# A change to a kernel

A Trainium2 kernel in raw Bass. Each change is traced through the code before it is run; then its result is given, and at the end why.

## The inputs

From the reference program:

~~~python
kernel_name = 'mk_vit_tower_postln_d2_tok_img256_r4_fbe535'
~~~

The reference program's inputs, by name, type and shape:

~~~text
x: float32 [4, 64, 56, 56]
L0_tok_W1: float32 [576, 64]
L0_tok_b1: float32 [64]
L0_tok_W2: float32 [64, 576]
L0_tok_b2: float32 [576]
L0_tok_W3: float32 [576, 64]
L0_tok_b3: float32 [64]
L0_attn_norm1_g: float32 [64]
L0_attn_norm1_b: float32 [64]
L0_attn_conv_w: float32 [64, 1, 3]
L0_attn_conv_b: float32 [64]
L0_attn_in_proj_w: float32 [256, 64]
L0_attn_ssm_conv_w: float32 [128, 1, 4]
L0_attn_ssm_conv_b: float32 [128]
L0_attn_x_proj_w: float32 [68, 128]
L0_attn_dt_proj_w: float32 [128, 4]
L0_attn_dt_proj_b: float32 [128]
L0_attn_A_log: float32 [128, 32]
L0_attn_Dp: float32 [128]
L0_attn_out_proj_w: float32 [64, 128]
L0_attn_norm2_g: float32 [64]
L0_attn_norm2_b: float32 [64]
L0_attn_mlp_w1: float32 [256, 64]
L0_attn_mlp_b1: float32 [256]
L0_attn_mlp_w2: float32 [64, 256]
L0_attn_mlp_b2: float32 [64]
L0_ffn_W1: float32 [64, 256]
L0_ffn_b1: float32 [256]
L0_ffn_Wg: float32 [256, 8]
L0_ffn_bg: float32 [8]
L0_ffn_Wd: float32 [8, 256, 64]
L0_ffn_bd: float32 [8, 64]
L1_attn_W_qkv: float32 [64, 192]
L1_attn_b_qkv: float32 [192]
L1_ffn_attention_mask: float32 [8, 1, 1, 1024]
L1_ffn_wr: float32 [64, 1]
L1_ffn_br: float32 [1]
L1_ffn_w1: float32 [64, 256]
L1_ffn_b1: float32 [256]
L1_ffn_w2: float32 [256, 64]
L1_ffn_b2: float32 [64]
~~~

## The kernel

This version passes the check below. Parts that the changes do not touch are left out, as marked.

~~~python
from contextlib import ExitStack
import concourse.bass as bass
import numpy as np
from concourse import mybir
ALU = mybir.AluOpType
ACT = mybir.ActivationFunctionType
F32 = mybir.dt.float32
BF16 = mybir.dt.bfloat16
U32 = mybir.dt.uint32
AX_X = mybir.AxisListType.X
B, C, IMG = 4, 64, 56
L = IMG * IMG
T = B * L
ROWS = 8
CH = ROWS * IMG
NJ = L // CH
PW = IMG + 2
E, N_STATE, DT_RANK = 128, 32, 4
# ... lines 19 to 21 left out
EPS = 1e-5
LEAD = 2
def pairs(eng):
    with eng.Fori(0, 2) as half:
        with eng.Fori(0, NJ) as j:
            yield half * NJ + j, half, j
class Done:
    def __init__(self, sem, lead=LEAD):
        self.sem, self.lead = sem, lead
    def start(self, eng):
        eng.sem_inc(self.sem, self.lead)
    def wait(self, eng, n):
# ... lines 34 to 39 stand in the diff
    def at(self, iteration):
        self.base, self.k = iteration * self.per, 0
    def __call__(self, ins):
        ins.then_inc(self.sem, 1)
        self.k += 1
        assert self.k <= self.per
        self.eng.wait_ge(self.sem, self.base + self.k)
class Place:
    def __init__(self, nc, stage, ctx, sems):
        self.nc, self.stage, self.ctx, self.sems = nc, stage, ctx, sems
    def sb(self, name, shape, dt=F32):
        return self.ctx.enter_context(self.nc.sbuf_tensor(f"sb_{self.stage}_{name}", shape, dt))
    def bank(self, name, dt=F32):
        return self.ctx.enter_context(self.nc.psum_tensor(f"{self.stage}_{name}", [128, 512], dt))
    def sem(self, name):
        self.sems.append(self.nc.alloc_semaphore(name=f"{self.stage}_{name}"))
        return self.sems[-1]
# ... lines 57 to 79 left out
def tokenize(nc, sems, A):
    NT, RING = 5, 4
    STEPS = B * NT
    with ExitStack() as ctx:
# ... lines 84 to 94 left out
        w_in, cleared = m.sem("w_in"), m.sem("cleared")
# ... lines 96 to 106 left out
        def _(sp):
# ... lines 108 to 115 left out
            with sp.Fori(0, NJ) as j:
                for b in range(B):
                    prods.wait_free(sp, j * STEPS + (b * NT + NT - 1))
                    base = j * (ROWS * PW)
                    for tile, lo, off, ln in ((left, 0, 0, 580), (left, 64, 1, 579),
                                              (right, 0, 2, 578), (right, 64, PW + 2, 520)):
                        sp.dma_start(tile[lo:lo + 64, b, 0:ln],
                                     A["xpad"][b][:, bass.ds(base + off, ln)]).then_inc(patches_in[b], 16)
        @block.tensor
        def _(pe):
# ... lines 126 to 128 left out
            pe.wait_ge(cleared, 1)
# ... lines 130 to 156 left out
        def _(act):
# ... lines 158 to 161 left out
            act.wait_ge(cleared, 1)
            def relu(j, b):
# ... lines 164 to 168 left out
                act.activation(h1[0:C, b % 2, :], psH[b % 2][0:C, 0:CH], ACT.Relu, bias=b1[:]).then_inc(hidden.sem, 1)
            def finish(j, b):
                out_mm.wait(act, j * STEPS + (b * NT + NT - 1))
                act.wait_ge(h0_out[b], j * 16)
                act.activation(h0[:, b, :], psO[b % 2][0:C, 0:CH], ACT.Identity, bias=b3[:]).then_inc(h0_done.sem, 1)
            with act.Fori(0, NJ) as j:
                relu(j, 0)
                for q in range(STEPS):
# ... lines 177 to 180 left out
                    act.activation(gate[0:r, q % RING, :], psS[q % RING][0:r, 0:CH], ACT.Sigmoid,
                                   bias=b2[0:r, k:k + 1]).then_inc(gates.sem, 1)
# ... lines 183 to 188 left out
        def _(dve):
            prods.start(dve)
            dve.memset(h1[C:128, :, :], 0.0).then_inc(cleared, 1)
            with dve.Fori(0, NJ) as j:
                for q in range(STEPS):
# ... lines 194 to 199 left out
                    dve.tensor_tensor(gated[0:r, q % RING, :].rearrange("c (r w) -> c r w", w=IMG), patch(b, k),
                                      gate[0:r, q % RING, :].rearrange("c (r w) -> c r w", w=IMG),
                                      ALU.mult).then_inc(prods.sem, 1)
# ... lines 203 to 210 left out
NCH = 392
UNITS = 4
def layer_norm(nc, sems, A, name, src, dst, affine=None, pad=0, router=False):
    with ExitStack() as ctx:
# ... lines 215 to 217 left out
        x, sq, y, ln, rstd, nrm = (m.sb(n, [128, UNITS, NCH]) for n in ("x", "sq", "y", "ln", "rstd", "nrm"))
        ps_cen = [m.bank(f"ps_cen{u}") for u in range(UNITS)]
        ps_var = [m.bank(f"ps_var{u}") for u in range(UNITS)]
        w_in, ready, padded = m.sem("w_in"), m.sem("ready"), m.sem("padded")
        x_in = [m.sem(f"x_in{u}") for u in range(UNITS)]
        y_out = [m.sem(f"y_out{u}") for u in range(UNITS)]
        cen_mm, var_mm, squares, lns = (m.done(n, UNITS) for n in ("cen_mm", "var_mm", "squares", "lns"))
        wr, br, w_row = m.sb("wr", [128, 128]), m.sb("br", [2, 1]), m.sb("w_row", [2, UNITS, NCH])
        w_mm, w_read = m.done("w_mm", UNITS), m.done("w_read", UNITS)
        w_out = [m.sem(f"w_out{u}") for u in range(UNITS)] if router else None
        rstds, nrms, y_done = (m.done(n, UNITS) for n in ("rstds", "nrms", "y_done"))
        block = ctx.enter_context(nc.Block())
# ... lines 230 to 238 stand in the diff
        @block.sync
        def _(sp):
            sp.dma_start(center[:], A["c_center"]).then_inc(w_in, 16)
            sp.dma_start(mean[:], A["c_mean"]).then_inc(w_in, 16)
            sp.dma_start(eps[:], A["c_eps"]).then_inc(w_in, 16)
            if affine is not None:
                for i, a in enumerate(affine):
                    for s in range(2):
                        sp.dma_start(gb[C * s:C * s + C, i:i + 1], A[a]).then_inc(w_in, 16)
            if router:
                sp.dma_start(wr[:], A["wr"]).then_inc(w_in, 16)
                sp.dma_start(br[:], A["br"]).then_inc(w_in, 16)
            for k, u in units(sp):
                cen_mm.wait_free(sp, k * UNITS + u)
                for s in range(2):
                    sp.dma_start(x[C * s:C * s + C, u, :], A[src][:, columns(k, u, s, L, 0)]).then_inc(x_in[u], 16)
        @block.tensor
        def _(pe):
            cen_mm.start(pe)
# ... lines 258 to 275 stand in the diff
        @block.scalar
        def _(act):
            for d in (squares, lns, rstds):
# ... lines 279 to 296 stand in the diff
        @block.vector
        def _(dve):
            nrms.start(dve)
            y_done.start(dve)
            w_read.start(dve)
# ... lines 302 to 309 stand in the diff
                    if affine is None:
                        dve.wait_ge(y_out[u], k * 32)
                        if router:
                            w_mm.wait_free(dve, k * UNITS + u)
# ... lines 314 to 326 stand in the diff
                                      ALU.add).then_inc(y_done.sem, 1)
        @block.gpsimd
        def _(pool):
            if pad:
                pool.wait_ge(ready, 1)
                for b in range(B):
                    for at in (b * span, b * span + pad + L):
                        pool.dma_start(A[dst][:, at:at + pad], zero[:, 0:pad],).then_inc(padded, 16)
                pool.wait_ge(padded, 16 * 2 * B)
            for k, u in units(pool):
                (nrms if affine is None else y_done).wait(pool, k * UNITS + u)
                if router:
                    w_read.wait(pool, k * UNITS + u)
                for s in range(2):
                    pool.dma_start(A[dst][:, columns(k, u, s, span, pad)], y[C * s:C * s + C, u, :]).then_inc(y_out[u], 16)
                if router:
                    for s in range(2):
                        pool.dma_start(A["w"][:, columns(k, u, s, L, 0)], w_row[s:s + 1, u, :]).then_inc(w_out[u], 16)
            for u in range(UNITS):
                if router:
                    pool.wait_ge(w_out[u], 32 * ITER)
                pool.wait_ge(y_out[u], 32 * ITER)
U_ROW, B_ROW, C_ROW, SZ_ROW, DTP_ROW = range(5)
def in_projection(nc, sems, A):
    with ExitStack() as ctx:
        m = Place(nc, "inp", ctx, sems)
        cw, cb = m.sb("cw", [C, 3]), m.sb("cb", [C, 1])
        w_in_proj = m.sb("w_in_proj", [C, 2 * E])
        sw, sbias = m.sb("sw", [E, 4]), m.sb("sbias", [E, 1])
        w_b, w_c = m.sb("w_b", [E, 128]), m.sb("w_c", [E, 128])
        w_dtr, w_dt, dt_b = m.sb("w_dtr", [E, DT_RANK]), m.sb("w_dt", [DT_RANK, E]), m.sb("dt_b", [E, 1])
        win = m.sb("win", [C, B, CH + 2])
        hc = m.sb("hc", [C, B, CH])
        xin = m.sb("xin", [E, B, CH + 3])
        cacc = m.sb("cacc", [E, B, CH])
        res, dtr = m.sb("res", [E, B, 5, CH]), m.sb("dtr", [DT_RANK, B, CH])
        ps_x = [m.bank(f"ps_x{p}") for p in range(2)]
        ps_z = [m.bank(f"ps_z{p}") for p in range(2)]
        ps_b, ps_c, ps_r, ps_d = m.bank("ps_b"), m.bank("ps_c"), m.bank("ps_r"), m.bank("ps_d")
        w_in = m.sem("w_in")
        win_in = [m.sem(f"win_in{b}") for b in range(B)]
        out = [m.sem(f"out{b}") for b in range(B)]
        hc_done, xz_mm, x_read, u_done = (m.done(n, B) for n in ("hc_done", "xz_mm", "x_read", "u_done"))
# ... lines 370 to 376 stand in the diff
                   (w_dt, "dt_proj_w"), (dt_b, "dt_proj_b")]
        NW = 16 * len(weights)
        @block.sync
        def _(sp):
            for t, a in weights:
                sp.dma_start(t[:], A[a]).then_inc(w_in, 16)
            with sp.Fori(0, NJ) as j:
                for b in range(B):
                    hc_done.wait_free(sp, j * B + b)
                    sp.dma_start(win[:, b, :],
                                 A["hn"][:, bass.ds(j * CH + b * (L + 4) + 1, CH + 2)]).then_inc(win_in[b], 16)
        @block.vector
        def _(dve):
            for d in (hc_done, x_read, conv_done):
                d.start(dve)
            dve.memset(xin[:, :, CH:CH + 3], 0.0).then_inc(cleared, 1)
# ... lines 393 to 480 stand in the diff
                for b in range(B):
                    dt_done.wait(pool, j * B + b)
                    pool.dma_start(A["mamba"][:, :, bass.ds(j * CH + b * L, CH)], res[:, b, :, :]).then_inc(out[b], 16)
            for b in range(B):
                pool.wait_ge(out[b], 16 * NJ)
def step_sizes(nc, sems, A):
    with ExitStack() as ctx:
        m = Place(nc, "dts", ctx, sems)
# ... lines 489 to 502 stand in the diff
        def _(sp):
            with sp.Fori(0, ITER) as k:
                for i in range(NU):
                    cols = bass.ds(k * (NU * CH) + i * CH, CH)
                    vals.wait_free(sp, k * NU + i)
                    for t, row in ((x, DTP_ROW), (u, U_ROW)):
                        sp.dma_start(t[:, i, :], A["mamba"][:, row, cols]).then_inc(x_in[i], 16)
        @block.scalar
        def _(act):
# ... lines 512 to 570 stand in the diff
                for i in range(NU):
                    all_done.wait(pool, k * NU + i)
                    pool.dma_start(A["dt_parts"][:, :, :, bass.ds(k * (NU * CH) + i * CH, CH)].rearrange("e v i t -> e (v i) t"),
                                   parts[:, i, :, :, :].rearrange("e v i t -> e (v i) t")).then_inc(out[i], 16)
            for i in range(NU):
                pool.wait_ge(out[i], 16 * ITER)
def selective_scan(nc, sems, A):
    G = E // DT_RANK
    RING = 8
    Y_LAG, SCAN_LAG = 6, 1
    order_of = [8 * (i % 4) + i // 4 for i in range(G)]
    with ExitStack() as ctx:
# ... lines 583 to 585 left out
        a_neg, dp = m.sb("a_neg", [128, G]), m.sb("dp", [E, 1])
        dtq, duq = m.sb("dtq", [96, 2, 4, CH], BF16), m.sb("duq", [96, 2, 4, CH], BF16)
        mid = m.sb("mid", [E, 2, DTP_ROW, CH])
# ... lines 589 to 593 left out
        y1, yz = m.sb("y1", [E, 2, CH]), m.sb("yz", [E, 2, CH])
# ... lines 595 to 597 left out
        w_in, a_ready, cleared = m.sem("w_in"), m.sem("a_ready"), m.sem("cleared")
# ... lines 599 to 606 left out
        def _(sp):
            for t, a in ((sel, "c_sel"), (ysel, "c_ysel"), (a_neg, "A_log"), (dp, "Dp")):
                sp.dma_start(t[:], A[a]).then_inc(w_in, 16)
            with sp.Fori(0, NJ) as j:
                for b in range(B):
# ... lines 612 to 618 left out
                    sp.dma_start(mid[:, p, :, :], A["mamba"][:, 0:DTP_ROW, cols]).then_inc(c_in[p], 16)
# ... lines 620 to 647 left out
        def _(act):
# ... lines 649 to 651 left out
            act.activation(a_neg[:], a_neg[:], ACT.Exp).then_inc(a_ready, 1)
# ... lines 653 to 655 left out
            act.wait_ge(cleared, 1)
            kept.start(act)
            with act.Fori(0, NJ) as j:
                for i in range(B * G + 2):
                    if i < B * G:
# ... lines 661 to 663 left out
                        act.activation(decay[:, i % RING, :], ps_dt[i % 2][:, 0:CH], ACT.Exp,
                                       scale=a_neg[:, g:g + 1]).then_inc(decays.sem, 1)
                    if i >= 2:
                        scans.wait(act, j * (B * G) + (i - 2))
                        act.activation(last[:, i - 2:i - 1], h[:, (i - 2) % RING, CH - 1:CH],
                                       ACT.Copy).then_inc(kept.sem, 1)
        @block.vector
        def _(dve):
            for d in (driven, scans, y_done):
                d.start(dve)
            dve.memset(last[:], 0.0).then_inc(cleared, 1)
            dve.wait_ge(w_in, 64)
            order = Order(dve, steps, B)
            def finish(j, b):
                p = b % 2
                y_mm.wait(dve, j * (B * G) + (b * G + G - 1))
                order(dve.scalar_tensor_tensor(y1[:, p, :], mid[:, p, U_ROW, :], dp[:], ps_y[p][:, 0:CH], ALU.mult, ALU.add))
                dve.wait_ge(out[p], (j * 2 + b // 2) * 16)
                dve.tensor_tensor(yz[:, p, :], y1[:, p, :], mid[:, p, SZ_ROW, :], ALU.mult).then_inc(y_done.sem, 1)
            with dve.Fori(0, NJ) as j:
                order.at(j)
                for i in range(B * G + SCAN_LAG):
                    if i < B * G:
# ... lines 687 to 691 left out
                        dve.tensor_tensor(drive[:, i % RING, :], ps_du[i % 4][:, 0:CH], mid[:, b % 2, B_ROW, :],
                                          ALU.mult).then_inc(driven.sem, 1)
                    if i >= SCAN_LAG:
# ... lines 695 to 700 left out
                        dve.tensor_tensor_scan(h[:, i2 % RING, :], decay[:, i2 % RING, :], drive[:, i2 % RING, :],
                                               last[:, i2:i2 + 1], ALU.mult, ALU.add).then_inc(scans.sem, 1)
# ... lines 703 to 706 left out
        def _(pool):
# ... lines 708 to 711 left out
            with pool.Fori(0, NJ) as j:
                for i in range(B * G):
# ... lines 714 to 716 left out
                    pool.tensor_tensor(ch[:, i % RING, :], h[:, i % RING, :], mid[:, b % 2, C_ROW, :],
                                       ALU.mult).then_inc(weighted.sem, 1)
# ... lines 719 to 723 left out
def out_projection(nc, sems, A):
    with ExitStack() as ctx:
        m = Place(nc, "outp", ctx, sems)
        w = m.sb("w", [E, C])
        yz, h0, h1 = m.sb("yz", [E, 2, CH]), m.sb("h0", [C, 2, CH]), m.sb("h1", [C, 2, CH])
        ps = [m.bank(f"ps{p}") for p in range(2)]
        w_in = m.sem("w_in")
        x_in = [m.sem(f"x_in{p}") for p in range(2)]
# ... lines 732 to 735 left out
        def _(sp):
            sp.dma_start(w[:], A["out_proj_w"]).then_inc(w_in, 16)
            with sp.Fori(0, T // CH // 2) as k:
                for p in range(2):
                    added.wait_free(sp, k * 2 + p)
                    for t, a in ((yz, "yz"), (h0, "h0")):
                        sp.dma_start(t[:, p, :], A[a][:, bass.ds(k * (2 * CH) + p * CH, CH)]).then_inc(x_in[p], 16)
        @block.tensor
        def _(pe):
            mm.start(pe)
            pe.wait_ge(w_in, 16)
            with pe.Fori(0, T // CH // 2) as k:
                for p in range(2):
                    pe.wait_ge(x_in[p], k * 32 + 32)
# ... lines 750 to 752 left out
        def _(dve):
            added.start(dve)
            with dve.Fori(0, T // CH // 2) as k:
                for p in range(2):
                    dve.wait_ge(x_in[p], k * 32 + 32)
                    dve.wait_ge(out[p], k * 16)
                    mm.wait(dve, k * 2 + p)
                    dve.tensor_tensor(h1[:, p, :], ps[p][0:C, 0:CH], h0[:, p, :], ALU.add).then_inc(added.sem, 1)
# ... lines 761 to 768 left out
def mlp(nc, sems, A, name, src, dst, weights, func, table, adds=(), gate=None):
    U = 4
    with ExitStack() as ctx:
# ... lines 772 to 783 left out
        x_in = [m.sem(f"x_in{u}") for u in range(U)]
# ... lines 785 to 788 left out
        n_in = 16 * (1 + len(adds) + (gate is not None))
        K = T // CH // U
        @block.sync
        def _(sp):
# ... lines 793 to 797 left out
            with sp.Fori(0, K) as k:
                for u in range(U):
                    cols = bass.ds(k * (U * CH) + u * CH, CH)
                    y_done.wait_free(sp, k * U + u)
                    sp.dma_start(x[0:C, u, :], A[src][:, cols]).then_inc(x_in[u], 16)
                    for i, a in enumerate(adds):
                        sp.dma_start(more[:, u, i, :], A[a][:, cols]).then_inc(x_in[u], 16)
                    if gate is not None:
                        sp.dma_start(g[:, u, :], A[gate][:, cols]).then_inc(x_in[u], 16)
        @block.tensor
        def _(pe):
# ... lines 809 to 812 left out
            with pe.Fori(0, K) as k:
                for i in range(U + 1):
                    if i < U:
                        n, p = k * U + i, i % 2
                        pe.wait_ge(x_in[i], k * n_in + n_in)
# ... lines 818 to 822 left out
                        if gate is not None:
# ... lines 824 to 834 left out
        def _(act):
# ... lines 836 to 839 left out
            with act.Fori(0, K) as k:
                for u in range(U):
# ... lines 842 to 844 left out
                    for i in range(2):
                        a = act.activation(hid[:, p, i, :], ps_h[p][i][:, 0:CH], func, bias=b1[:, i:i + 1])
                    a.then_inc(hidden.sem, 1)
                    if gate is not None:
                        gate_mm.wait(act, n)
                        y_read.wait_free(act, n)
                        act.activation(gs[:, u, :], ps_g[p][0:C, 0:CH], ACT.Copy).then_inc(gates.sem, 1)
        @block.vector
        def _(dve):
# ... lines 854 to 858 left out
            with dve.Fori(0, K) as k:
                for i in range(U + 1):
                    if i < U:
# ... lines 862 to 865 left out
                        if gate is None:
# ... lines 867 to 889 left out
def experts(nc, sems, A):
    TT, NTT, U = 112, 4, 4
    with ExitStack() as ctx:
# ... lines 893 to 909 left out
        x_in = [m.sem(f"x_in{u}") for u in range(U)]
# ... lines 911 to 1032 left out
        def _(dve):
# ... lines 1034 to 1038 left out
            order = Order(dve, steps, U * 9)
            def add(k, c):
# ... lines 1041 to 1099 left out
KT = 128
NKT = -(-L // KT)
# ... lines 1102 to 1105 left out
STAIR = 1664
# ... lines 1107 to 1110 left out
def qkv(nc, sems, A):
# ... lines 1112 to 1114 left out
    with ExitStack() as ctx:
# ... lines 1116 to 1119 left out
        qk, rest = m.sb("qk", [2 * C, 2, CH]), m.sb("rest", [2 * C, 2, CH])
        parts = m.sb("parts", [2 * C, 2, 3, CH], BF16)
# ... lines 1122 to 1128 left out
        x_in = [m.sem(f"x_in{p}") for p in range(2)]
# ... lines 1130 to 1186 left out
        def _(dve):
# ... lines 1188 to 1193 left out
            order = Order(dve, steps, 4 * 2 * NJ)
# ... lines 1195 to 1244 left out
class Cut:
# ... lines 1246 to 1255 left out
        self.parts = max(sum(t == u for u, _, _ in self.maxima) for t in range(NKT))
# ... lines 1257 to 1264 left out
    def order(self, attend=True, maxima=True):
        done, end, joined_at = 0, 0.93 * self.NG, None
        for i in range(self.NG + WEIGH_LAG if attend else 0):
            for h in range(2):
                if h == 0 and i < self.NG:
                    yield "scores", i
                if h == 1 and i >= WEIGH_LAG:
                    yield "weigh", i - WEIGH_LAG
                    if self.last[i - WEIGH_LAG]:
                        yield "copy", i - WEIGH_LAG
                upto = min(self.NM, round(self.NM * (i + h / 2 + 0.5) / end)) if maxima else 0
                for r in range(done, upto):
                    yield "maxima", r
                if maxima and done < self.NM <= upto:
                    yield "join", 0
                    joined_at = i
                done = upto
            if i - 1 == joined_at:
                yield "turn", 0
        if not attend:
            yield from (("maxima", r) for r in range(self.NM))
            yield "join", 0
            yield "turn", 0
# ... lines 1288 to 1292 left out
def attention(nc, sems, A):
    half, n_heads = L // 2, B * HEADS
    with ExitStack() as ctx:
# ... lines 1296 to 1303 left out
        neg, parts = m.sb("neg", [NKT, 2, KT]), m.sb("parts", [NKT, 2, 2, KT], BF16)
        NP, NS, NR = 5, 2, 3
# ... lines 1306 to 1336 left out
        def work(cut):
# ... lines 1338 to 1354 left out
            def pe_head(pe, n, it, p, attend, maxima, load):
# ... lines 1356 to 1362 left out
                for step, i in cut.order(attend, maxima):
                    if step == "scores":
# ... lines 1365 to 1368 left out
                        for u, kt in enumerate(tiles):
# ... lines 1370 to 1372 left out
                            mult = pe.matmul(dst, kb2[:, p, k0:k0 + KT], qb2[:, p, q0:q0 + CH],
                                             start=True, stop=lo >= hi)
                            if lo < hi:
                                at = STAIR + lo - k0
                                mult = pe.matmul(dst[:, lo - q0:hi - q0], ident[:], stair_kq[:, at:at + hi - lo],
                                                 start=False, stop=True)
                        mult.then_inc(score_mm.sem, 1)
                    elif step == "weigh":
# ... lines 1381 to 1385 left out
                        for u, kt in enumerate(tiles):
                            k = kt % 4
                            mult = pe.matmul(ps_o[32 * k:32 * k + 32, 0:CH], vh[:, p, kt, :], prob[:, s, u, :],
                                             start=kt < 4, stop=kt >= n_tiles - 4, tile_position=(0, 32 * k))
                        mult.then_inc(pv_mm.sem, 1)
                    elif step == "maxima":
# ... lines 1392 to 1397 left out
                        mult = pe.matmul(ps_m[s][:, 0:k1 - k0], qb1[:, q, q0:q0 + KT], kb1[:, q, k0:k1],
                                         start=True, stop=not masked)
                        if masked:
                            at = STAIR + lo - q0
                            mult = pe.matmul(ps_m[s][:, lo - k0:k1 - k0], (ident_low if q0 < half else ident)[:],
# ... lines 1403 to 1504 left out
def add_attention(nc, sems, A):
    R, NR = 96, HEADS * 4 * (HD + 1) // 96
    with ExitStack() as ctx:
# ... lines 1508 to 1510 left out
        ln, rec, y, t3 = (m.sb(n, [C, B, CH]) for n in ("ln", "rec", "y", "t3"))
        ps = [m.bank(f"ps{b}") for b in range(B)]
        w_in = m.sem("w_in")
        x_in = [m.sem(f"x_in{b}") for b in range(B)]
# ... lines 1515 to 1528 left out
        def _(pe):
            mm.start(pe)
            pe.wait_ge(w_in, 16)
            with pe.Fori(0, NJ) as j:
                for b in range(B):
                    pe.wait_ge(x_in[b], j * 64 + 64)
                    quots.wait_free(pe, j * B + b)
                    for i in range(NR):
                        mult = pe.matmul(ps[b][:, 0:CH], pick[:, i, :], o[:, b, i, :], start=i == 0, stop=i == NR - 1)
# ... lines 1538 to 1577 left out
def pick_tokens(nc, sems, A):
    W = L // 32
    with ExitStack() as ctx:
        m = Place(nc, "pick", ctx, sems)
        w, hit = m.sb("w", [128, W]), m.sb("hit", [128, W])
        group, before = m.sb("group", [128, 128]), m.sb("before", [128, 128])
        key, bit = m.sb("key", [128, 1], U32), m.sb("bit", [128, 1], U32)
        cand, flip, edge = m.sb("cand", [128, 1], U32), m.sb("flip", [128, 1], U32), m.sb("edge", [128, 1], U32)
        count, enough = m.sb("count", [128, 1]), m.sb("enough", [128, 1], U32)
# ... lines 1587 to 1770 left out
~~~

## The check

Each version is built for the chip and then run in the instruction-level simulator with its race detector on. The run must end, and the outputs must be finite and agree with the reference within bounds. A version can fail by a data race, a semaphore race, a deadlock, NaN or inf, wrong values, a read of memory that it has not written, or a refusal by the build. The simulator fills memory that was never written with NaN and refuses most reads of bytes that still belong to an earlier tile.

## Change 1, to the kernel above

~~~diff
--- before.py
+++ after.py
@@ -34,6 +34,14 @@
         eng.wait_ge(self.sem, n + (1 + self.lead))
     def wait_free(self, eng, n, depth=None):
         eng.wait_ge(self.sem, n + (1 + self.lead - (depth or self.lead)))
+def flow(eng, count, per, lag):
+    for u in range(per):
+        yield lambda d, u=u: (0, u - d) if u >= d else None
+    with eng.Fori(1, count) as k:
+        for u in range(per):
+            yield lambda d, u=u: (k, u - d) if u >= d else (k - 1, u - d + per)
+    for u in range(lag):
+        yield lambda d, u=u: (count - 1, u - d + per) if u < d else None
 class Order:
     def __init__(self, eng, sem, per_iteration):
         self.eng, self.sem, self.per = eng, sem, per_iteration
@@ -230,9 +238,9 @@
         n_w = 3 + (0 if affine is None else 4) + (2 if router else 0)
         span = L + 2 * pad
         ITER = L // NCH // 2
-        def units(eng, skew=0):
+        def units(eng):
             with eng.Fori(0, ITER) as k:
-                for u in range(UNITS + skew):
+                for u in range(UNITS):
                     yield k, u
         def columns(k, u, s, width, first):
             return bass.ds(k * (2 * NCH) + (u // 2 * NCH + (2 * s + u % 2) * width + first), NCH)
@@ -258,18 +266,19 @@
             var_mm.start(pe)
             w_mm.start(pe)
             pe.wait_ge(w_in, 16 * n_w)
-            for k, u in units(pe, 4 if router else 2):
-                if u < UNITS:
+            for item in flow(pe, ITER, UNITS, 3 if router else 1):
+                if item(0):
+                    k, u = item(0)
                     pe.wait_ge(x_in[u], k * 32 + 32)
                     nrms.wait_free(pe, k * UNITS + u)
                     pe.matmul(ps_cen[u][:, 0:NCH], center[:], x[:, u, :], start=True, stop=True).then_inc(cen_mm.sem, 1)
-                if 2 <= u < UNITS + 2:
-                    v = u - 2
+                if item(1):
+                    k, v = item(1)
                     squares.wait(pe, k * UNITS + v)
                     (w_read if router else lns).wait_free(pe, k * UNITS + v)
                     pe.matmul(ps_var[v][:, 0:NCH], mean[:], sq[:, v, :], start=True, stop=True).then_inc(var_mm.sem, 1)
-                if router and u >= 4:
-                    v = u - 4
+                if router and item(3):
+                    k, v = item(3)
                     lns.wait(pe, k * UNITS + v)
                     nrms.wait(pe, k * UNITS + v)
                     pe.matmul(ps_var[v][:, 0:NCH], wr[:], y[:, v, :], start=True, stop=True).then_inc(w_mm.sem, 1)
@@ -279,18 +288,19 @@
                 d.start(act)
             act.preload_act_table_set("natural_log_exp_and_others")
             act.wait_ge(w_in, 16 * n_w)
-            for k, u in units(act, 3):
-                if u < UNITS:
+            for item in flow(act, ITER, UNITS, 2):
+                if item(0):
+                    k, u = item(0)
                     cen_mm.wait(act, k * UNITS + u)
                     var_mm.wait_free(act, k * UNITS + u)
                     act.activation(sq[:, u, :], ps_cen[u][:, 0:NCH], ACT.Square).then_inc(squares.sem, 1)
-                if 2 <= u < UNITS + 2:
-                    v = u - 2
+                if item(1):
+                    k, v = item(1)
                     var_mm.wait(act, k * UNITS + v)
                     rstds.wait_free(act, k * UNITS + v)
                     act.activation(ln[:, v, :], ps_var[v][:, 0:NCH], ACT.Ln, bias=eps[:]).then_inc(lns.sem, 1)
-                if u >= 3:
-                    v = u - 3
+                if item(2):
+                    k, v = item(2)
                     lns.wait(act, k * UNITS + v)
                     nrms.wait_free(act, k * UNITS + v)
                     act.activation(rstd[:, v, :], ln[:, v, :], ACT.Exp, scale=-0.5).then_inc(rstds.sem, 1)
@@ -302,8 +312,9 @@
             if pad:
                 dve.memset(zero[:], 0.0).then_inc(ready, 1)
             dve.wait_ge(w_in, 16 * n_w)
-            for k, u in units(dve, 2 if router else 1):
-                if u < UNITS:
+            for item in flow(dve, ITER, UNITS, 2 if router else 1):
+                if item(0):
+                    k, u = item(0)
                     squares.wait(dve, k * UNITS + u)
                     rstds.wait(dve, k * UNITS + u)
                     out = nrm if affine is not None else y
@@ -314,13 +325,13 @@
                     else:
                         y_done.wait_free(dve, k * UNITS + u)
                     dve.tensor_tensor(out[:, u, :], ps_cen[u][:, 0:NCH], rstd[:, u, :], ALU.mult).then_inc(nrms.sem, 1)
-                if u >= 2 and router:
-                    v = u - 2
+                if router and item(2):
+                    k, v = item(2)
                     w_mm.wait(dve, k * UNITS + v)
                     dve.wait_ge(w_out[v], k * 32)
                     dve.tensor_scalar(w_row[:, v, :], ps_var[v][0:2, 0:NCH], br[:], None, ALU.add).then_inc(w_read.sem, 1)
-                if u >= 1 and affine is not None:
-                    v = u - 1
+                if affine is not None and item(1):
+                    k, v = item(1)
                     nrms.wait(dve, k * UNITS + v)
                     dve.wait_ge(y_out[v], k * 32)
                     dve.tensor_scalar(y[:, v, :], nrm[:, v, :], gb[:, 0:1], gb[:, 1:2], ALU.mult,
@@ -370,7 +381,7 @@
         conv_done, z_done = m.done("conv_done", B), m.done("z_done", B)
         bcr_mm, bc_done, dtr_done, dt_mm, dt_done = (m.done(n, B) for n in ("bcr_mm", "bc_done", "dtr_done",
                                                                             "dt_mm", "dt_done"))
-        dve_steps, cleared = m.sem("dve_steps"), m.sem("cleared")
+        dve_steps, dve_steps2, cleared = m.sem("dve_steps"), m.sem("dve_steps2"), m.sem("cleared")
         block = ctx.enter_context(nc.Block())
         weights = [(cw, "conv_w"), (cb, "conv_b"), (w_in_proj, "in_proj_w"), (sw, "ssm_conv_w"),
                    (sbias, "ssm_conv_b"), (w_b, "xp_b"), (w_c, "xp_c"), (w_dtr, "xp_dt"),
@@ -393,88 +404,93 @@
             dve.wait_ge(w_in, NW)
             dve.tensor_scalar(cw[:, 1:2], cw[:, 1:2], 1.0, None, ALU.add).then_inc(cleared, 1)
             dve.wait_ge(cleared, 2)
-            order = Order(dve, dve_steps, 6 * B)
-            with dve.Fori(0, NJ) as j:
-                order.at(j)
-                for i in range(B + 1):
-                    if i < B:
-                        n = j * B + i
-                        dve.wait_ge(win_in[i], j * 16 + 16)
-                        xz_mm.wait_free(dve, n)
-                        a = hc[:, i, :]
-                        order(dve.tensor_scalar(a, win[:, i, 0:CH], cw[:, 0:1], cb[:, 0:1], ALU.mult, ALU.add))
-                        order(dve.scalar_tensor_tensor(a, win[:, i, 1:CH + 1], cw[:, 1:2], a, ALU.mult, ALU.add))
-                        dve.scalar_tensor_tensor(a, win[:, i, 2:CH + 2], cw[:, 2:3], a, ALU.mult,
-                                                 ALU.add).then_inc(hc_done.sem, 1)
-                    if i >= 1:
-                        b = i - 1
-                        n = j * B + b
-                        order(dve.tensor_copy(xin[:, b, 0:3], xin[:, b, CH:CH + 3]))
-                        xz_mm.wait(dve, n)
-                        dve.tensor_copy(xin[:, b, 3:CH + 3], ps_x[b % 2][:, 0:CH]).then_inc(x_read.sem, 1)
-                        x_read.wait(dve, n)
-                        u_done.wait_free(dve, n)
-                        a = cacc[:, b, :]
-                        order(dve.tensor_scalar(a, xin[:, b, 0:CH], sw[:, 0:1], sbias[:], ALU.mult, ALU.add))
-                        for k in (1, 2):
-                            order(dve.scalar_tensor_tensor(a, xin[:, b, k:CH + k], sw[:, k:k + 1], a,
-                                                           ALU.mult, ALU.add))
-                        dve.scalar_tensor_tensor(a, xin[:, b, 3:CH + 3], sw[:, 3:4], a, ALU.mult,
-                                                 ALU.add).then_inc(conv_done.sem, 1)
+            order, order2 = Order(dve, dve_steps, 2), Order(dve, dve_steps2, 4)
+            for item in flow(dve, NJ, B, 1):
+                if item(0):
+                    j, i = item(0)
+                    n = j * B + i
+                    order.at(n)
+                    dve.wait_ge(win_in[i], j * 16 + 16)
+                    xz_mm.wait_free(dve, n)
+                    a = hc[:, i, :]
+                    order(dve.tensor_scalar(a, win[:, i, 0:CH], cw[:, 0:1], cb[:, 0:1], ALU.mult, ALU.add))
+                    order(dve.scalar_tensor_tensor(a, win[:, i, 1:CH + 1], cw[:, 1:2], a, ALU.mult, ALU.add))
+                    dve.scalar_tensor_tensor(a, win[:, i, 2:CH + 2], cw[:, 2:3], a, ALU.mult,
+                                             ALU.add).then_inc(hc_done.sem, 1)
+                if item(1):
+                    j, b = item(1)
+                    n = j * B + b
+                    order2.at(n)
+                    order2(dve.tensor_copy(xin[:, b, 0:3], xin[:, b, CH:CH + 3]))
+                    xz_mm.wait(dve, n)
+                    dve.tensor_copy(xin[:, b, 3:CH + 3], ps_x[b % 2][:, 0:CH]).then_inc(x_read.sem, 1)
+                    x_read.wait(dve, n)
+                    u_done.wait_free(dve, n)
+                    a = cacc[:, b, :]
+                    order2(dve.tensor_scalar(a, xin[:, b, 0:CH], sw[:, 0:1], sbias[:], ALU.mult, ALU.add))
+                    for k in (1, 2):
+                        order2(dve.scalar_tensor_tensor(a, xin[:, b, k:CH + k], sw[:, k:k + 1], a,
+                                                        ALU.mult, ALU.add))
+                    dve.scalar_tensor_tensor(a, xin[:, b, 3:CH + 3], sw[:, 3:4], a, ALU.mult,
+                                             ALU.add).then_inc(conv_done.sem, 1)
         @block.tensor
         def _(pe):
             for d in (xz_mm, bcr_mm, dt_mm):
                 d.start(pe)
             pe.wait_ge(w_in, NW)
-            with pe.Fori(0, NJ) as j:
-                for i in range(B + 2):
-                    if i < B:
-                        n, p = j * B + i, i % 2
-                        hc_done.wait(pe, n)
-                        x_read.wait_free(pe, n, 2)
-                        z_done.wait_free(pe, n, 2)
-                        pe.matmul(ps_x[p][:, 0:CH], w_in_proj[:, 0:E], hc[:, i, :], start=True, stop=True)
-                        pe.matmul(ps_z[p][:, 0:CH], w_in_proj[:, E:2 * E], hc[:, i, :], start=True,
-                                  stop=True).then_inc(xz_mm.sem, 1)
-                    if 1 <= i < B + 1:
-                        n, u = j * B + (i - 1), res[:, i - 1, U_ROW, :]
-                        u_done.wait(pe, n)
-                        bc_done.wait_free(pe, n, 1)
-                        dtr_done.wait_free(pe, n, 1)
-                        pe.matmul(ps_b[:, 0:CH], w_b[:], u, start=True, stop=True)
-                        pe.matmul(ps_c[:, 0:CH], w_c[:], u, start=True, stop=True)
-                        pe.matmul(ps_r[0:DT_RANK, 0:CH], w_dtr[:], u, start=True, stop=True).then_inc(bcr_mm.sem, 1)
-                    if i >= 2:
-                        n = j * B + (i - 2)
-                        dtr_done.wait(pe, n)
-                        dt_done.wait_free(pe, n, 1)
-                        pe.matmul(ps_d[:, 0:CH], w_dt[:], dtr[:, i - 2, :], start=True, stop=True).then_inc(dt_mm.sem, 1)
+            for item in flow(pe, NJ, B, 2):
+                if item(0):
+                    j, i = item(0)
+                    n, p = j * B + i, i % 2
+                    hc_done.wait(pe, n)
+                    x_read.wait_free(pe, n, 2)
+                    z_done.wait_free(pe, n, 2)
+                    pe.matmul(ps_x[p][:, 0:CH], w_in_proj[:, 0:E], hc[:, i, :], start=True, stop=True)
+                    pe.matmul(ps_z[p][:, 0:CH], w_in_proj[:, E:2 * E], hc[:, i, :], start=True,
+                              stop=True).then_inc(xz_mm.sem, 1)
+                if item(1):
+                    j, b = item(1)
+                    n, u = j * B + b, res[:, b, U_ROW, :]
+                    u_done.wait(pe, n)
+                    bc_done.wait_free(pe, n, 1)
+                    dtr_done.wait_free(pe, n, 1)
+                    pe.matmul(ps_b[:, 0:CH], w_b[:], u, start=True, stop=True)
+                    pe.matmul(ps_c[:, 0:CH], w_c[:], u, start=True, stop=True)
+                    pe.matmul(ps_r[0:DT_RANK, 0:CH], w_dtr[:], u, start=True, stop=True).then_inc(bcr_mm.sem, 1)
+                if item(2):
+                    j, b = item(2)
+                    n = j * B + b
+                    dtr_done.wait(pe, n)
+                    dt_done.wait_free(pe, n, 1)
+                    pe.matmul(ps_d[:, 0:CH], w_dt[:], dtr[:, b, :], start=True, stop=True).then_inc(dt_mm.sem, 1)
         @block.scalar
         def _(act):
             for d in (u_done, z_done, bc_done, dtr_done, dt_done):
                 d.start(act)
             act.preload_act_table_set("silu_and_others")
             act.wait_ge(w_in, NW)
-            with act.Fori(0, NJ) as j:
-                for i in range(B + 2):
-                    if i < B:
-                        n = j * B + i
-                        xz_mm.wait(act, n)
-                        act.wait_ge(out[i], j * 16)
-                        act.activation(res[:, i, SZ_ROW, :], ps_z[i % 2][:, 0:CH], ACT.Silu).then_inc(z_done.sem, 1)
-                    if 1 <= i < B + 1:
-                        n, b = j * B + (i - 1), i - 1
-                        conv_done.wait(act, n)
-                        act.activation(res[:, b, U_ROW, :], cacc[:, b, :], ACT.Silu).then_inc(u_done.sem, 1)
-                        bcr_mm.wait(act, n)
-                        act.activation(dtr[:, b, :], ps_r[0:DT_RANK, 0:CH], ACT.Copy).then_inc(dtr_done.sem, 1)
-                        act.activation(res[:, b, B_ROW, :], ps_b[:, 0:CH], ACT.Copy)
-                        act.activation(res[:, b, C_ROW, :], ps_c[:, 0:CH], ACT.Copy).then_inc(bc_done.sem, 1)
-                    if i >= 2:
-                        n, b = j * B + (i - 2), i - 2
-                        dt_mm.wait(act, n)
-                        act.activation(res[:, b, DTP_ROW, :], ps_d[:, 0:CH], ACT.Identity,
-                                       bias=dt_b[:]).then_inc(dt_done.sem, 1)
+            for item in flow(act, NJ, B, 2):
+                if item(0):
+                    j, i = item(0)
+                    n = j * B + i
+                    xz_mm.wait(act, n)
+                    act.wait_ge(out[i], j * 16)
+                    act.activation(res[:, i, SZ_ROW, :], ps_z[i % 2][:, 0:CH], ACT.Silu).then_inc(z_done.sem, 1)
+                if item(1):
+                    j, b = item(1)
+                    n = j * B + b
+                    conv_done.wait(act, n)
+                    act.activation(res[:, b, U_ROW, :], cacc[:, b, :], ACT.Silu).then_inc(u_done.sem, 1)
+                    bcr_mm.wait(act, n)
+                    act.activation(dtr[:, b, :], ps_r[0:DT_RANK, 0:CH], ACT.Copy).then_inc(dtr_done.sem, 1)
+                    act.activation(res[:, b, B_ROW, :], ps_b[:, 0:CH], ACT.Copy)
+                    act.activation(res[:, b, C_ROW, :], ps_c[:, 0:CH], ACT.Copy).then_inc(bc_done.sem, 1)
+                if item(2):
+                    j, b = item(2)
+                    n = j * B + b
+                    dt_mm.wait(act, n)
+                    act.activation(res[:, b, DTP_ROW, :], ps_d[:, 0:CH], ACT.Identity,
+                                   bias=dt_b[:]).then_inc(dt_done.sem, 1)
         @block.gpsimd
         def _(pool):
             with pool.Fori(0, NJ) as j:
@@ -489,14 +505,14 @@
         NU = 4
         x, u = m.sb("x", [E, NU, CH]), m.sb("u", [E, NU, CH])
         e, w, lw = m.sb("e", [E, NU, CH]), m.sb("w", [E, NU, CH]), m.sb("lw", [E, NU, CH])
-        lost, top = m.sb("lost", [E, CH]), m.sb("top", [E, NU, CH])
+        lost, ln, top = m.sb("lost", [E, CH]), m.sb("ln", [E, CH]), m.sb("top", [E, NU, CH])
         val, rest = m.sb("val", [E, NU, 2, CH]), m.sb("rest", [E, NU, 2, CH])
         parts = m.sb("parts", [E, NU, 2, 3, CH], BF16)
         x_in = [m.sem(f"x_in{i}") for i in range(NU)]
         out = [m.sem(f"out{i}") for i in range(NU)]
         e_done, w_done, l_done, vals, firsts, rests, seconds, all_done = (
             m.done(n, NU) for n in ("e_done", "w_done", "l_done", "vals", "firsts", "rests", "seconds", "all_done"))
-        act_steps, dve_steps = m.sem("act_steps"), m.sem("dve_steps")
+        act_steps, dve_steps, dve_steps2 = m.sem("act_steps"), m.sem("dve_steps"), m.sem("dve_steps2")
         block = ctx.enter_context(nc.Block())
         ITER = T // CH // NU
         @block.sync
@@ -512,59 +528,61 @@
             for d in (e_done, l_done, firsts, seconds):
                 d.start(act)
             act.preload_act_table_set("natural_log_exp_and_others")
-            order = Order(act, act_steps, NU)
-            with act.Fori(0, ITER) as k:
-                order.at(k)
-                for i in range(NU + 3):
-                    if i < NU:
-                        act.wait_ge(x_in[i], k * 32 + 32)
-                        vals.wait_free(act, k * NU + i)
-                        order(act.activation(e[:, i, :], x[:, i, :], ACT.Abs))
-                        act.activation(e[:, i, :], e[:, i, :], ACT.Exp, scale=-1.0).then_inc(e_done.sem, 1)
-                    if 1 <= i < NU + 1:
-                        w_done.wait(act, k * NU + (i - 1))
-                        act.activation(lw[:, i - 1, :], w[:, i - 1, :], ACT.Ln).then_inc(l_done.sem, 1)
-                    if 2 <= i < NU + 2:
-                        v = i - 2
-                        vals.wait(act, k * NU + v)
-                        act.wait_ge(out[v], k * 16)
-                        act.activation(parts[:, v, :, 0, :], val[:, v, :, :], ACT.Copy).then_inc(firsts.sem, 1)
-                    if i >= 3:
-                        v = i - 3
-                        rests.wait(act, k * NU + v)
-                        act.activation(parts[:, v, :, 1, :], rest[:, v, :, :], ACT.Copy).then_inc(seconds.sem, 1)
+            order = Order(act, act_steps, 1)
+            for item in flow(act, ITER, NU, 3):
+                if item(0):
+                    k, i = item(0)
+                    order.at(k * NU + i)
+                    act.wait_ge(x_in[i], k * 32 + 32)
+                    vals.wait_free(act, k * NU + i)
+                    order(act.activation(e[:, i, :], x[:, i, :], ACT.Abs))
+                    act.activation(e[:, i, :], e[:, i, :], ACT.Exp, scale=-1.0).then_inc(e_done.sem, 1)
+                if item(1):
+                    k, v = item(1)
+                    w_done.wait(act, k * NU + v)
+                    act.activation(lw[:, v, :], w[:, v, :], ACT.Ln).then_inc(l_done.sem, 1)
+                if item(2):
+                    k, v = item(2)
+                    vals.wait(act, k * NU + v)
+                    act.wait_ge(out[v], k * 16)
+                    act.activation(parts[:, v, :, 0, :], val[:, v, :, :], ACT.Copy).then_inc(firsts.sem, 1)
+                if item(3):
+                    k, v = item(3)
+                    rests.wait(act, k * NU + v)
+                    act.activation(parts[:, v, :, 1, :], rest[:, v, :, :], ACT.Copy).then_inc(seconds.sem, 1)
         @block.vector
         def _(dve):
             for d in (w_done, vals, rests, all_done):
                 d.start(dve)
-            order = Order(dve, dve_steps, 4 * NU)
-            with dve.Fori(0, ITER) as k:
-                order.at(k)
-                for i in range(NU + 3):
-                    if i < NU:
-                        e_done.wait(dve, k * NU + i)
-                        l_done.wait_free(dve, k * NU + i)
-                        dve.tensor_scalar(w[:, i, :], e[:, i, :], 1.0, None, ALU.add).then_inc(w_done.sem, 1)
-                        w_done.wait(dve, k * NU + i)
-                        order(dve.scalar_tensor_tensor(lost[:], w[:, i, :], -1.0, e[:, i, :], ALU.add, ALU.subtract))
-                        order(dve.scalar_tensor_tensor(top[:, i, :], x[:, i, :], 0.0, lost[:], ALU.max, ALU.subtract))
-                    if 1 <= i < NU + 1:
-                        v = i - 1
-                        l_done.wait(dve, k * NU + v)
-                        all_done.wait_free(dve, k * NU + v)
-                        order(dve.scalar_tensor_tensor(lost[:], w[:, v, :], 1.0, lw[:, v, :], ALU.is_gt, ALU.mult))
-                        order(dve.tensor_tensor(val[:, v, 0, :], top[:, v, :], lost[:], ALU.add))
-                        dve.tensor_tensor(val[:, v, 1, :], val[:, v, 0, :], u[:, v, :], ALU.mult).then_inc(vals.sem, 1)
-                    if 2 <= i < NU + 2:
-                        v = i - 2
-                        firsts.wait(dve, k * NU + v)
-                        dve.tensor_tensor(rest[:, v, :, :], val[:, v, :, :], parts[:, v, :, 0, :],
-                                          ALU.subtract).then_inc(rests.sem, 1)
-                    if i >= 3:
-                        v = i - 3
-                        seconds.wait(dve, k * NU + v)
-                        dve.tensor_tensor(parts[:, v, :, 2, :], rest[:, v, :, :], parts[:, v, :, 1, :],
-                                          ALU.subtract).then_inc(all_done.sem, 1)
+            order, order2 = Order(dve, dve_steps, 2), Order(dve, dve_steps2, 2)
+            for item in flow(dve, ITER, NU, 3):
+                if item(0):
+                    k, i = item(0)
+                    order.at(k * NU + i)
+                    e_done.wait(dve, k * NU + i)
+                    l_done.wait_free(dve, k * NU + i)
+                    dve.tensor_scalar(w[:, i, :], e[:, i, :], 1.0, None, ALU.add).then_inc(w_done.sem, 1)
+                    w_done.wait(dve, k * NU + i)
+                    order(dve.scalar_tensor_tensor(lost[:], w[:, i, :], -1.0, e[:, i, :], ALU.add, ALU.subtract))
+                    order(dve.scalar_tensor_tensor(top[:, i, :], x[:, i, :], 0.0, lost[:], ALU.max, ALU.subtract))
+                if item(1):
+                    k, v = item(1)
+                    order2.at(k * NU + v)
+                    l_done.wait(dve, k * NU + v)
+                    all_done.wait_free(dve, k * NU + v)
+                    order2(dve.scalar_tensor_tensor(ln[:], w[:, v, :], 1.0, lw[:, v, :], ALU.is_gt, ALU.mult))
+                    order2(dve.tensor_tensor(val[:, v, 0, :], top[:, v, :], ln[:], ALU.add))
+                    dve.tensor_tensor(val[:, v, 1, :], val[:, v, 0, :], u[:, v, :], ALU.mult).then_inc(vals.sem, 1)
+                if item(2):
+                    k, v = item(2)
+                    firsts.wait(dve, k * NU + v)
+                    dve.tensor_tensor(rest[:, v, :, :], val[:, v, :, :], parts[:, v, :, 0, :],
+                                      ALU.subtract).then_inc(rests.sem, 1)
+                if item(3):
+                    k, v = item(3)
+                    seconds.wait(dve, k * NU + v)
+                    dve.tensor_tensor(parts[:, v, :, 2, :], rest[:, v, :, :], parts[:, v, :, 1, :],
+                                      ALU.subtract).then_inc(all_done.sem, 1)
         @block.gpsimd
         def _(pool):
             with pool.Fori(0, ITER) as k:
~~~

### Trace

**Step 1. Hunks in order.**
- `flow` is new: a prologue with Python ints, `Fori(1, count)`, and an epilogue of `lag` steps.
- `units` loses `skew`.
- `layer_norm`: PE, ACT and DVE bodies are re-driven by `flow`. They touch `ps_cen`, `ps_var`, `sq`, `ln`, `rstd`, `nrm`, `y`, `w_row` and their Done semaphores.
- `in_projection`: new `dve_steps2`. DVE, PE and ACT bodies use `flow`. They touch `hc`, `xin`, `cacc`, `res`, `dtr`, `ps_x`, `ps_z`, `ps_b`, `ps_c`, `ps_r`, `ps_d`.
- `step_sizes`: new tile `ln` [E, CH], new `dve_steps2`. ACT and DVE bodies use `flow`.

**Step 2. Does `flow` visit each unit once?** Take per=4, lag=3, count=7. Prologue u=0..3: d=0 gives 0..3, d=1 gives 0..2, d=2 gives 0..1, d=3 gives 0. In the loop with k=1, u=0: d=1 gives (0,3), d=2 gives (0,2), d=3 gives (0,1); u=3 gives (1,3), (1,2), (1,1), (1,0). Epilogue u=0: d=1 gives (6,3), d=2 (6,2), d=3 (6,1), d=0 None. u=1: d=1 None, d=2 (6,3), d=3 (6,2). u=2: only d=3, (6,3). Every stage covers 0..27 in order. A tuple is truthy even when it is (0, 0), and `u=u` fixes the binding. With t the global step, stage d handles unit t-d.

**Step 3. Counting convention.** `wait` asks for n+1+lead after `start` adds lead, so unit n is finished. `wait_free` asks for n+1+lead-depth: unit n-depth is finished. With lead 4 (UNITS, B and NU are all 4) that means n-4. Constants in the prologue stay at least 1 for Done waits. `y_out`, `w_out` and `out` waits become a literal 0 there, which any count meets. Whether the builder objects to a literal zero is not printed.

**Step 4. layer_norm, router form: a cycle?** ITER = 3136/392/2 = 4, so 16 units.
- PE step t: cen(t) needs nrms(t-4); var(t-1) needs squares(t-1) and w_read(t-5); w(t-3) needs lns and nrms of t-3.
- ACT step t: square(t) needs cen(t), var(t-4); ln(t-1) needs var(t-1), rstds(t-5); exp(t-2) needs nrms(t-6).
- DVE step t: nrms(t) needs rstds(t), from ACT step t+2, w_mm(t-4) and `y_out`; w_read(t-2) needs w_mm(t-2), from PE step t+1.

Take nrms(8). ACT step 10 needs var(9), in PE step 10. PE must pass cen(10), needing nrms(6), w(6) in step 9, needing nrms(6), and var(9)'s w_read(5), issued in DVE step 7. That w_read(5) needs w(5), PE step 8, which needs nrms(5). All precede nrms(8). At the tail, nrms(15) needs ACT t=17, an epilogue step; w(15) is PE t=18, the third epilogue step; w_read(15) is DVE t=17, its second. Lags 3, 2 and 2 suffice. Pool waits `w_read` of n, produced at DVE step n+2, while DVE first needs that unit's `y_out` at step n+4. No cycle forms.

**Step 5. Its memory.** Does w(t-3) overwrite `ps_var[v]` before Ln reads it? `lns.wait(pe, ...)` precedes it. The next var in the bank needs w_read(n-4), which follows w_mm. `ps_cen[u]` is rewritten after nrms(n-4), which itself waited squares, so ACT and DVE reads are both behind it and do not collide on the bank. `sq` waits var_mm(n-4), `ln` waits rstds(n-4), `rstd` waits nrms(n-4), `y` waits `y_out` and w_mm(n-4), and `w_row` waits `w_out`. Ln to Exp on ACT has `lns.wait`. The affine form has `nrms.wait(dve)` before `nrm` is read, `y_done.wait_free` before it is rewritten, and `y_out` before `y`. Lag 1 covers item(1), and nonrouter PE lag 1 covers var.

**Step 6. Order in in_projection.** `order` has per 2: two calls, then a `hc_done` increment. `order2` has per 4: tensor_copy, tensor_scalar, two loop calls. For n=0 the waits are 1,2 and 1..4; for n=5 they are 11,12 and 21..24; for n=27 they are 55,56 and 109..112. Item(1) trails by a unit, which is why separate semaphores matter: each has one producer whose next increment follows its wait on the same engine. Could a wait be met by another increment? No, given those exact counts.

**Step 7. in_projection cycle.** PE t: xz(t) needs hc(t), x_read(t-2), z_done(t-2); bcr(t-1) needs u(t-1), bc and dtr(t-2); dt(t-2) needs dtr(t-2), dt_done(t-3). ACT t: z(t), then u(t-1), a wait for bcr(t-1), the copies, then dt_done(t-2). DVE t: hc(t), then x_read(t-1) and conv(t-1). At t=4, the newly overlapped point: hc(4) needs xz(0); xz(4) needs x_read(2), DVE step 3; z(4) needs `out[0]` at 16, whose DMA needs dt_done(0), ACT step 2. conv(3) leads to u(3), bcr(3), dtr(3); dt(2) then goes ahead. The final dt(27) sits at t=29 on PE and ACT, lag 2. It progresses.

**Step 8. in_projection overlap hazards.** Unit 4 starts while unit 3 is unfinished. `ps_x[0]` for unit 4 versus unit 2's read: depth 2 closes it. Unit 3 uses bank 1. `ps_b`, `ps_c`, `ps_r` are single banks: `bc_done` and `dtr_done` at depth 1. `ps_d`: `dt_done` at depth 1. `res[:, 0]` for unit 4 follows the `out[0]` wait on ACT in item(0), before U, B, C and DTP are rewritten. PE's old read of U is behind bcr(0), which ACT waited. `dtr[:, 0]`: ACT waited dt_mm(0). `cacc`: `u_done.wait_free`. `xin[:, b, 0:3]` takes the tail written by unit n-4, whose `x_read` was waited, or the memset closed by `cleared`. The slot per image is intact.

**Step 9. step_sizes.** Why a new `ln`? `lost` serves item(0), with both calls waited, and `ln` serves item(1), waited by `order2` after its write. It is [128, 448] fp32, 1792 bytes, written before `val` reads it; the tile list totals about 97 KB. Counts: `order` 2 per unit, `order2` 2, ACT `order` 1; all match.
ACT t: e(t), lw(t-1), firsts(t-2), seconds(t-3). DVE t: w(t), val(t-1), rest(t-2), parts2(t-3). ACT's needs come from DVE step t-1: w(t-1), vals(t-2), rests(t-3). DVE's come from ACT step t. DVE's val(t-1) needs all_done(t-5), its own step t-2. Acyclic, with lag 3 on both.

**Step 10. Its reuse.** e(4) waits vals(0), which follows DVE's reads of `e[0]` and `w`. `lw[0]` has the same cover. `top[0]` is read by val(0) at step 1, rewritten at step 4. `parts[0]` waits `out[0]` on ACT, and DVE inherits it through `firsts.wait`. `rest[0]` is rewritten after seconds(0) was waited. `x` and `u` reload after vals(n-4). The val half 1 read in `rest` is ordered through vals and firsts.

**Step 11. Weighing.** No orphan count, cycle or uncovered reuse appears. The riskiest new access is unit 4's ACT write into `res[:, 0]` while unit 3 is in flight, closed by `act.wait_ge(out[i], j * 16)`. What remains is builder handling of literal zero waits and nested register expressions, plus two more semaphores; none shows a refusal. The forecast is a pass.

Verdict before the run: it passes the check (chance of passing: 88 in 100).

### Result

The version passed the check.

## Why change 1 passed

A near version deadlocked:

~~~text
DeadlockException: Deadlock detected!
simulate(): machine quiescent with 9 timeline(s) still parked — deadlock:
  Core 0: ACT waits for PE, PE waits for DVE, DVE waits for ACT.
  The program has branches, so an instruction said to be still to come may never run.
  Core 0: ACT is stuck at I-27242 (EventSemaphore, just before kernel.py:301): ln5_var_mm (Sem112) is 8 and must be >= 9. PE I-27088 (Matmult, kernel.py:279) adds 1 on each pass of its loop, and PE is stuck in that loop at I-27120; 5 more instructions would add to it.
[cut]
~~~

From that version to this one:

~~~diff
--- before.py
+++ after.py
@@ -267,5 +267,5 @@
             w_mm.start(pe)
             pe.wait_ge(w_in, 16 * n_w)
-            for item in flow(pe, ITER, UNITS, 4 if router else 2):
+            for item in flow(pe, ITER, UNITS, 3 if router else 1):
                 if item(0):
                     k, u = item(0)
@@ -273,11 +273,11 @@
                     nrms.wait_free(pe, k * UNITS + u)
                     pe.matmul(ps_cen[u][:, 0:NCH], center[:], x[:, u, :], start=True, stop=True).then_inc(cen_mm.sem, 1)
-                if item(2):
-                    k, v = item(2)
+                if item(1):
+                    k, v = item(1)
                     squares.wait(pe, k * UNITS + v)
                     (w_read if router else lns).wait_free(pe, k * UNITS + v)
                     pe.matmul(ps_var[v][:, 0:NCH], mean[:], sq[:, v, :], start=True, stop=True).then_inc(var_mm.sem, 1)
-                if router and item(4):
-                    k, v = item(4)
+                if router and item(3):
+                    k, v = item(3)
                     lns.wait(pe, k * UNITS + v)
                     nrms.wait(pe, k * UNITS + v)
@@ -289,5 +289,5 @@
             act.preload_act_table_set("natural_log_exp_and_others")
             act.wait_ge(w_in, 16 * n_w)
-            for item in flow(act, ITER, UNITS, 3):
+            for item in flow(act, ITER, UNITS, 2):
                 if item(0):
                     k, u = item(0)
@@ -295,11 +295,11 @@
                     var_mm.wait_free(act, k * UNITS + u)
                     act.activation(sq[:, u, :], ps_cen[u][:, 0:NCH], ACT.Square).then_inc(squares.sem, 1)
-                if item(2):
-                    k, v = item(2)
+                if item(1):
+                    k, v = item(1)
                     var_mm.wait(act, k * UNITS + v)
                     rstds.wait_free(act, k * UNITS + v)
                     act.activation(ln[:, v, :], ps_var[v][:, 0:NCH], ACT.Ln, bias=eps[:]).then_inc(lns.sem, 1)
-                if item(3):
-                    k, v = item(3)
+                if item(2):
+                    k, v = item(2)
                     lns.wait(act, k * UNITS + v)
                     nrms.wait_free(act, k * UNITS + v)
@@ -313,5 +313,5 @@
                 dve.memset(zero[:], 0.0).then_inc(ready, 1)
             dve.wait_ge(w_in, 16 * n_w)
-            for item in flow(dve, ITER, UNITS, 3 if router else 1):
+            for item in flow(dve, ITER, UNITS, 2 if router else 1):
                 if item(0):
                     k, u = item(0)
@@ -326,6 +326,6 @@
                         y_done.wait_free(dve, k * UNITS + u)
                     dve.tensor_tensor(out[:, u, :], ps_cen[u][:, 0:NCH], rstd[:, u, :], ALU.mult).then_inc(nrms.sem, 1)
-                if router and item(3):
-                    k, v = item(3)
+                if router and item(2):
+                    k, v = item(2)
                     w_mm.wait(dve, k * UNITS + v)
                     dve.wait_ge(w_out[v], k * 32)
~~~

The easiest place to break was the router form of `layer_norm`, in how far each stage lags. PE's var(m+4) waits for w_read(m) through `(w_read if router else lns).wait_free(pe, k * UNITS + v)`. DVE issues w_read(m) behind nrms(m+2), because of `if router and item(2):`. That needs exp(m+2), which ACT issues behind ln(m+3), and so needs only var(m+3). One unit of slack remains.

The near version put Ln and var at `item(2)`, Exp and w_read at `item(3)`. There w_read(0) sits behind nrms(3), which waits for exp(3). ACT issues exp(3) after ln(4), ln(4) waits for var(4), and var(4) waits for w_read(0): a closed ring.

The message fits. `start` adds 4, so `ln5_var_mm` at 8 means vars 0 to 3 are done, and 9 is the wait for unit 4. "ACT waits for PE, PE waits for DVE, DVE waits for ACT" is this ring. The printed part names only ACT's semaphore, and the rest is cut, so the PE and DVE waits are likely `w_read` and `rstds`.

The deciding rule comes from the code: waits block an engine's stream, so a stage cannot run before waits written ahead of it. The skill's PSUM page supports it with strict FIFO queues for ScalarE and VectorE.

The trace in hindsight. The forecast was right. Step 4 decided it: it placed w_read(5) in DVE step 7, w(5) in PE step 8 and ln(9) before exp(8) in ACT step 10, and found nothing that looped back to nrms(8). It traced one middle unit and the tail, and did not state the one-unit slack in general form.

Step 3's depth of 4 rests on the `done` helper, which is not printed; the near run's values 8 and 9 agree with it. Step 3's open doubt about a literal zero wait, and step 11's about nested register expressions and added semaphores, are settled by the pass for this build and simulator only; no chip run is recorded.

To carry over. When a pipelined loop's per-stage lags change and each buffer has a fixed number of slots, follow each slot-free wait through every engine's issue order, and check that what it finally needs on the waiting engine is issued ahead of the instruction doing the waiting.
